# A change to a kernel

A Trainium2 kernel in Tile for eight cores. Each change is traced through the code before it is run; then its result is given, and at the end why.

## The inputs

From the reference program:

~~~python
kernel_name = 'mk_flamingo_gated_d1_seqx_r2_960585'
~~~

The reference program's inputs, by name, type and shape, before any split over the cores:

~~~text
x: bfloat16 [8, 512, 1024]
ctx_2048: bfloat16 [8, 512, 1024]
g_xattn: bfloat16 [1]
g_ffn: bfloat16 [1]
L0_xattn_ssm_kernel: bfloat16 [64, 1024]
L0_xattn_D: bfloat16 [64]
L0_ffn_G: bfloat16 [1024, 8]
L0_ffn_gate_w: bfloat16 [8, 128, 1024]
L0_ffn_up_w: bfloat16 [8, 128, 1024]
L0_ffn_down_w: bfloat16 [8, 1024, 128]
L0_ffn_lora_A: bfloat16 [8, 16, 1024]
L0_ffn_lora_B: bfloat16 [8, 1024, 16]
~~~

## The kernel

This version passes the check below.

~~~python
from concourse import bass, mybir
import concourse.tile as tile
BF = mybir.dt.bfloat16
F32 = mybir.dt.float32
ALU = mybir.AluOpType
ACTF = mybir.ActivationFunctionType
NB = 8
L = 1024
NK = 8
HC = 8
E = 8
GROUP = [list(range(8))]
def input_shard_spec():
    shard = ("core_a", "core_b", "hbm")
    return {
        "x": (None, shard, None),
        "ctx_2048": (None, shard, None),
        "L0_xattn_ssm_kernel": (shard, None),
        "L0_xattn_D": (shard,),
    }
def V(t, off, *dims):
    b = t[:]
    return bass.AP(b.tensor, b.offset + off, [b.ap[0], *[list(d) for d in dims]])
def D_(t, off, *dims):
    b = t[tuple(slice(None) for _ in t.shape)]
    return bass.AP(b.tensor, b.offset + off, [list(d) for d in dims])
def kernel(tc: tile.TileContext, ins: dict, outs: list) -> None:
    nc = tc.nc
    x, ctx = ins["x"], ins["ctx_2048"]
    ssm, Dv = ins["L0_xattn_ssm_kernel"], ins["L0_xattn_D"]
    out = outs[0]
    order = [1, 2, 3, 4, 5, 6, 7, 0]
    from contextlib import ExitStack
    with ExitStack() as st:
        const = st.enter_context(tc.sbuf_pool(name="const", bufs=1))
        xin = st.enter_context(tc.sbuf_pool(name="xin", bufs=1))
        tp_ = st.enter_context(tc.sbuf_pool(name="toep", bufs=1))
        rows = st.enter_context(tc.sbuf_pool(name="rows", bufs=2))
        scr = st.enter_context(tc.sbuf_pool(name="scr", bufs=3))
        kvp = st.enter_context(tc.sbuf_pool(name="kvp", bufs=2))
        small = st.enter_context(tc.sbuf_pool(name="small", bufs=3))
        ffn = st.enter_context(tc.sbuf_pool(name="ffn", bufs=2))
        rec = st.enter_context(tc.sbuf_pool(name="rec", bufs=1))
        ps_y = st.enter_context(tc.psum_pool(name="ps_y", bufs=2))
        ps_m = st.enter_context(tc.psum_pool(name="ps_m", bufs=2))
        ps_f = st.enter_context(tc.psum_pool(name="ps_f", bufs=4))
        ident = const.tile([128, 128], BF, name="ident")
        nc.gpsimd.memset(ident[:], 1.0)
        nc.gpsimd.affine_select(out=ident[:], in_=ident[:], pattern=[[-1, 128]], base=0,
                                channel_multiplier=1, compare_op=ALU.is_equal, fill=0.0)
        flip = const.tile([128, 128], BF, name="flip")
        nc.gpsimd.memset(flip[:], 1.0)
        nc.gpsimd.affine_select(out=flip[:], in_=flip[:], pattern=[[1, 128]], base=-127,
                                channel_multiplier=1, compare_op=ALU.is_equal, fill=0.0)
        ones = const.tile([128, 128], BF, name="ones")
        nc.gpsimd.memset(ones[:], 1.0 / L)
        nhalf = const.tile([128, 1], F32, name="nhalf")
        nc.gpsimd.memset(nhalf[:], -0.5)
        etile = const.tile([128, E], F32, name="etile")
        nc.gpsimd.memset(etile[:], 2.718281828459045)
        xt, ct, tt = {}, {}, {}
        def load_rows(t):
            a, b = order[2 * t], order[2 * t + 1]
            for (src, d, nm) in ((ctx, ct, "ct"), (x, xt, "xt")):
                tl = xin.tile([128, L], BF, name=f"{nm}{t}")
                if b == a + 1:
                    nc.sync.dma_start(out=tl[:], in_=src[:, 8 * a:8 * a + 16, :].rearrange("b s l -> s b l"))
                else:
                    nc.sync.dma_start(out=tl[0:64, :], in_=src[:, 8 * a:8 * a + 8, :].rearrange("b s l -> s b l"))
                    nc.sync.dma_start(out=tl[64:128, :], in_=src[:, 8 * b:8 * b + 8, :].rearrange("b s l -> s b l"))
                d[t] = tl
        def load_toep(h):
            T = tp_.tile([128, L], BF, name=f"T{h}")
            if h:
                nc.sync.dma_start(out=T[:], in_=D_(ssm, h * L - 127, [1, 128], [1, L]))
            else:
                pad = nc.dram_tensor("hpad", [1, 256], BF)
                z = const.tile([1, 256], BF, name="z")
                nc.gpsimd.memset(z[:], 0.0)
                nc.sync.dma_start(out=z[:, 128:256], in_=ssm[0:1, 0:128])
                nc.sync.dma_start(out=pad[:, :], in_=z[:])
                nc.sync.dma_start(out=T[:, 128:L], in_=D_(ssm, 1, [1, 128], [1, L - 128]))
                nc.sync.dma_start(out=T[:, 0:128], in_=D_(pad, 1, [1, 128], [1, 128]))
            tt[h] = T
        def fix_toep(h):
            T = tt[h]
            nc.gpsimd.affine_select(out=T[:, 0:128], in_=T[:, 0:128], pattern=[[1, 128]], base=-127,
                                    channel_multiplier=1, compare_op=ALU.is_ge, fill=0.0)
            nc.vector.scalar_tensor_tensor(out=T[:, 0:128], in0=flip[:], scalar=Dbc[:, h:h + 1],
                                           in1=T[:, 0:128], op0=ALU.mult, op1=ALU.add)
        gv = const.tile([128, 2], BF, name="gv")
        Dbc = const.tile([128, HC], BF, name="Dbc")
        tg = const.tile([128, 2], F32, name="tg")
        warm = const.tile([128, 1], F32, name="warm")
        nc.scalar.activation(warm[:], nhalf[:], ACTF.Silu)
        def load_consts():
            nc.gpsimd.dma_start(out=gv[:, 0:1], in_=D_(ins["g_xattn"], 0, [0, 128], [1, 1]))
            nc.gpsimd.dma_start(out=gv[:, 1:2], in_=D_(ins["g_ffn"], 0, [0, 128], [1, 1]))
            nc.gpsimd.dma_start(out=Dbc[:], in_=D_(Dv, 0, [0, 128], [1, HC]))
            nc.scalar.activation(tg[:], gv[:], ACTF.Tanh)
        Wg = const.tile([128, NK, E * 128], BF, name="Wg")
        Wu = const.tile([128, NK, E * 128], BF, name="Wu")
        Wx = const.tile([128, NK, 144], BF, name="Wx")
        Wd = const.tile([128, E + 1, L], BF, name="Wd")
        lbn = const.tile([128, E, 128], BF, name="lbn")
        gw = ins["L0_ffn_gate_w"][:, :, :].rearrange("e f h -> (e f) h")
        uw = ins["L0_ffn_up_w"][:, :, :].rearrange("e f h -> (e f) h")
        la = ins["L0_ffn_lora_A"][:, :, :].rearrange("e r h -> (e r) h")
        def load_w1():
            nc.sync.dma_start(out=Wx[:, :, 128:136], in_=ins["L0_ffn_G"][:, :].rearrange("(k p) e -> p k e", p=128))
            nc.sync.dma_start(out=lbn[:], in_=ins["L0_ffn_lora_B"][:, :, :].rearrange("e (p q) r -> p e (q r)", p=128))
            nc.sync.dma_start_transpose(out=Wx[:, :, 0:128], in_=la)
            nc.sync.dma_start_transpose(out=Wg[:, :, 0:512], in_=gw[0:512, :])
            nc.sync.dma_start_transpose(out=Wu[:, :, 0:512], in_=uw[0:512, :])
        def load_w2():
            nc.sync.dma_start_transpose(out=Wg[:, :, 512:1024], in_=gw[512:1024, :])
            nc.sync.dma_start_transpose(out=Wu[:, :, 512:1024], in_=uw[512:1024, :])
            for e in range(E):
                nc.sync.dma_start_transpose(out=Wd[:, e:e + 1, :], in_=ins["L0_ffn_down_w"][e, :, :])
        def prep_lora_b():
            ps = ps_m.tile([128, NK, 128], BF, name="m")
            lb2 = scr.tile([128, 8, 128], BF, name="scr")
            nc.gpsimd.tensor_copy(V(lb2, 0, [16, 8], [128, 8], [1, 16]), V(lbn, 0, [128, 8], [16, 8], [1, 16]))
            for q in range(8):
                nc.tensor.transpose(ps[:, q, :], lb2[:, q, :], ident[:])
            nc.scalar.copy(V(Wd, E * L, [8, 128], [1, 8]), V(ps, 0, [1, 128], [128, 8]))
        S = {}
        def prep_rows(t):
            xs, cs = xt[t], ct[t]
            kT = rows.tile([128, 2, NK, 96], BF, name="kT")
            ps = ps_m.tile([128, NK, 128], BF, name="m")
            cr = scr.tile([128, L], BF, name="scr")
            (nc.vector if t == 0 else nc.gpsimd).tensor_copy(cr[:], V(cs, L - 1, [-1, L]))
            for k in range(NK):
                nc.tensor.transpose(ps[:, k, :], cr[:, (7 - k) * 128:(8 - k) * 128], ident[:])
            for h in range(2):
                nc.scalar.copy(kT[:, h, :, 0:64], ps[:, :, h * 64:h * 64 + 64])
                if t == 0:
                    nc.vector.tensor_copy(kT[:, h, :, 64:96], ps[:, :, h * 64:h * 64 + 32])
                else:
                    nc.gpsimd.tensor_copy(kT[:, h, :, 64:96], kT[:, h, :, 0:32])
            stt = small.tile([128, 2, 6], F32, name="bst")
            mv = small.tile([128, 2], F32, name="mv")
            rs = small.tile([128, 1], F32, name="rs")
            for c in range(2):
                nc.vector.bn_stats(stt[:, c, :], xs[:, c * 512:(c + 1) * 512])
            nc.vector.bn_aggr(mv[:], stt[:])
            nc.vector.tensor_scalar(rs[:], mv[:, 1:2], 1e-5, None, ALU.add)
            nc.gpsimd.tensor_tensor(rs[:], rs[:], nhalf[:], ALU.pow)
            nc.vector.tensor_scalar(rs[:], rs[:], tg[:, 0:1], None, ALU.mult)
            qn = scr.tile([128, L], BF, name="scr")
            nc.vector.tensor_scalar(qn[:], xs[:], mv[:, 0:1], rs[:], ALU.subtract, ALU.mult)
            qe = rows.tile([128, 2, NK, 120], BF, name="qe")
            ps2 = ps_m.tile([128, NK, 128], BF, name="m")
            for k in range(NK):
                nc.tensor.transpose(ps2[:, k, :], qn[:, k * 128:(k + 1) * 128], ident[:])
            for h in range(2):
                nc.scalar.copy(qe[:, h, :, 24:88], ps2[:, :, h * 64:h * 64 + 64])
                nc.gpsimd.tensor_copy(qe[:, h, :, 0:24], qe[:, h, :, 64:88])
                nc.gpsimd.tensor_copy(qe[:, h, :, 88:120], qe[:, h, :, 24:56])
            x1T = ffn.tile([128, NK, 128], BF, name="x1T")
            S["row", t] = kT, qe, x1T
        def kvm(i):
            t, hh = divmod(i, 2)
            kT = S["row", t][0]
            kv = kvp.tile([128, NK, 288], BF, name="kv")
            ko = hh * NK * 96
            nc.vector.tensor_tensor(V(kv, 0, [288, NK], [64, 4], [1, 64]),
                                    V(kT, ko, [96, NK], [0, 4], [1, 64]),
                                    V(kT, ko, [96, NK], [8, 4], [1, 64]), ALU.mult)
            nc.vector.tensor_tensor(V(kv, 256, [288, NK], [1, 32]),
                                    V(kT, ko, [96, NK], [1, 32]),
                                    V(kT, ko + 32, [96, NK], [1, 32]), ALU.mult)
            S["kv", i] = kv
        def conv(i):
            T = tt[order[i]]
            kv = S["kv", i]
            ye = kvp.tile([128, NK, 4, 88], BF, name="ye")
            y4 = kvp.tile([128, NK, 32], BF, name="y4")
            b4 = ps_m.tile([128, NK, 32], F32, name="m")
            for d in range(NK):
                nc.tensor.matmul(b4[:, d:NK, :], T[:, d * 128:(d + 1) * 128], kv[:, 0:NK - d, 256:288],
                                 start=d == 0, stop=d == NK - 1)
            nc.scalar.copy(y4[:], b4[:])
            for p in range(4):
                yb = ps_y.tile([128, 2, 256], F32, name="y")
                for d in range(2 * p + 2):
                    lhsT = T[:, d * 128:(d + 1) * 128]
                    if d <= 2 * p:
                        nc.tensor.matmul(yb[:], lhsT, kv[:, 2 * p - d:2 * p - d + 2, 0:256],
                                         start=d == 0, stop=False)
                    else:
                        nc.tensor.matmul(yb[:, 1, :], lhsT, kv[:, 0, 0:256], start=False, stop=True)
                nc.scalar.copy(V(ye, 2 * p * 352 + 24, [352, 2], [88, 4], [1, 64]),
                               V(yb, 0, [256, 2], [64, 4], [1, 64]))
                nc.scalar.copy(V(ye, 2 * p * 352 + 88, [352, 2], [88, 3], [1, 24]),
                               V(yb, 64 + 40, [256, 2], [64, 3], [1, 24]))
            S["y", i] = ye, y4
        def prod(i):
            t, hh = divmod(i, 2)
            qe = S["row", t][1]
            ye, y4 = S["y", i]
            qo = hh * NK * 120
            Z = kvp.tile([128, NK, 8, 64], BF, name="Z")
            nc.vector.tensor_tensor(V(Z, 0, [512, NK], [64, 4], [1, 64]),
                                    V(ye, 24, [352, NK], [88, 4], [1, 64]),
                                    V(qe, qo + 24, [120, NK], [8, 4], [1, 64]), ALU.mult)
            nc.vector.tensor_tensor(V(Z, 256, [512, NK], [32, 2], [1, 32]),
                                    V(y4, 0, [32, NK], [0, 2], [1, 32]),
                                    V(qe, qo + 56, [120, NK], [32, 2], [1, 32]), ALU.mult)
            nc.vector.tensor_tensor(V(Z, 320, [512, NK], [64, 3], [1, 64]),
                                    V(ye, 88 + 16, [352, NK], [80, 3], [1, 64]),
                                    V(qe, qo + 16, [120, NK], [-8, 3], [1, 64]), ALU.mult)
            nc.vector.tensor_tensor(V(Z, 0, [512, NK], [1, 256]), V(Z, 0, [512, NK], [1, 256]),
                                    V(Z, 256, [512, NK], [1, 256]), ALU.add)
            W2 = kvp.tile([128, NK, 2, 64], BF, name="W2")
            nc.vector.tensor_tensor(V(W2, 0, [128, NK], [1, 128]), V(Z, 0, [512, NK], [1, 128]),
                                    V(Z, 128, [512, NK], [1, 128]), ALU.add)
            S["w", i] = W2
        def red(i):
            t, hh = divmod(i, 2)
            x1T = S["row", t][2]
            W2 = S["w", i]
            xb = ps_m.tile([128, NK, 64], F32, name="m")
            nc.tensor.matmul(xb[:], ident[:], W2[:, :, 0, :], start=True, stop=False)
            nc.tensor.matmul(xb[:], ident[:], W2[:, :, 1, :], start=False, stop=False)
            for k in range(NK):
                nc.tensor.matmul(xb[:, k, :], xt[t][:, k * 128:(k + 1) * 128],
                                 ident[:, hh * 64:hh * 64 + 64], start=False, stop=k == NK - 1)
            nc.scalar.copy(x1T[:, :, hh * 64:hh * 64 + 64], xb[:])
        def ffn_a(t):
            x1T = S["row", t][2]
            mean = ps_m.tile([128, 128], F32, name="m")
            for k in range(NK):
                nc.tensor.matmul(mean[:], ones[:], x1T[:, k, :], start=k == 0, stop=k == NK - 1)
            xc = ffn.tile([128, NK, 128], BF, name="xc")
            nc.vector.tensor_tensor(xc[:], x1T[:], V(mean, 0, [0, NK], [1, 128]), ALU.subtract)
            sq = scr.tile([128, NK, 128], BF, name="scr")
            nc.scalar.activation(sq[:], xc[:], ACTF.Square)
            ms = ps_m.tile([128, 137], F32, name="m")
            for k in range(NK):
                nc.tensor.matmul(ms[:, 136:137], sq[:, k, :], ones[:, 0:1], start=k == 0, stop=k == NK - 1)
            for k in range(NK):
                nc.tensor.matmul(ms[:, 0:136], xc[:, k, :], Wx[:, k, 0:136], start=k == 0, stop=k == NK - 1)
            rstd = small.tile([128, 1], F32, name="rstd")
            nc.vector.tensor_scalar(rstd[:], ms[:, 136:137], 1e-5, None, ALU.add)
            nc.gpsimd.tensor_tensor(rstd[:], rstd[:], nhalf[:], ALU.pow)
            lg = small.tile([128, E], F32, name="lg")
            nc.vector.tensor_scalar(lg[:], ms[:, 128:136], rstd[:], None, ALU.mult)
            m8 = small.tile([128, 8], F32, name="m8")
            nc.vector.max(m8[:], lg[:])
            nc.vector.tensor_scalar(lg[:], lg[:], m8[:, 0:1], None, ALU.subtract)
            ex = small.tile([128, E], F32, name="ex")
            nc.gpsimd.tensor_tensor(ex[:], etile[:], lg[:], ALU.pow)
            sm = small.tile([128, 1], F32, name="sm")
            nc.vector.reduce_sum(sm[:], ex[:], axis=mybir.AxisListType.X)
            nc.vector.max(m8[:], ex[:])
            nc.vector.memset(m8[:, 2:8], -1.0)
            wr = small.tile([128, E], F32, name="wr")
            nc.vector.match_replace(wr[:], m8[:], ex[:], 0.0)
            nc.vector.tensor_tensor(wr[:], ex[:], wr[:], ALU.subtract)
            nc.vector.reciprocal(sm[:], sm[:])
            nc.vector.tensor_scalar(sm[:], sm[:], rstd[:], tg[:, 1:2], ALU.mult, ALU.mult)
            nc.vector.tensor_scalar(wr[:], wr[:], sm[:], None, ALU.mult)
            S["ffn", t] = x1T, xc, ms, rstd, wr
        def ffn_b(t):
            x1T, xc, ms, rstd, wr = S["ffn", t]
            gd = ffn.tile([128, (E + 1) * 128], BF, name="gd")
            gT = ffn.tile([128, E + 1, 128], BF, name="gT")
            nc.vector.tensor_tensor(V(gd, E * 128, [16, 8], [1, 16]), V(ms, 0, [16, 8], [1, 16]),
                                    V(wr, 0, [1, 8], [0, 16]), ALU.mult)
            for hf in range(2):
                g = ps_f.tile([128, 512], F32, name="f")
                u = ps_f.tile([128, 512], F32, name="f")
                for k in range(NK):
                    nc.tensor.matmul(g[:], xc[:, k, :], Wg[:, k, hf * 512:hf * 512 + 512],
                                     start=k == 0, stop=k == NK - 1)
                for k in range(NK):
                    nc.tensor.matmul(u[:], xc[:, k, :], Wu[:, k, hf * 512:hf * 512 + 512],
                                     start=k == 0, stop=k == NK - 1)
                sg = ffn.tile([128, 512], BF, name="sg")
                nc.scalar.activation(sg[:], g[:], ACTF.Silu, scale=rstd[:])
                for e in range(4):
                    ee = hf * 4 + e
                    nc.vector.scalar_tensor_tensor(out=gd[:, ee * 128:(ee + 1) * 128], in0=u[:, e * 128:(e + 1) * 128],
                                                   scalar=wr[:, ee:ee + 1], in1=sg[:, e * 128:(e + 1) * 128],
                                                   op0=ALU.mult, op1=ALU.mult)
                n = 4 + hf
                gp = ps_f.tile([128, 5, 128], BF, name="f")
                for e in range(n):
                    nc.tensor.transpose(gp[:, e, :], gd[:, (hf * 4 + e) * 128:(hf * 4 + e + 1) * 128], ident[:])
                nc.scalar.copy(gT[:, hf * 4:hf * 4 + n, :], gp[:, 0:n, :])
            S["g", t] = x1T, gT
        def ffn_c(t):
            x1T, gT = S["g", t]
            ob = ffn.tile([128, L], BF, name="ob")
            for hf in range(2):
                o = ps_f.tile([128, 512], F32, name="f")
                for k in range(4):
                    kk = hf * 4 + k
                    nc.tensor.matmul(o[:, k * 128:(k + 1) * 128], x1T[:, kk, :], ident[:], start=k == 0, stop=False)
                for e in range(E + 1):
                    nc.tensor.matmul(o[:], gT[:, e, :], Wd[:, e, hf * 512:hf * 512 + 512],
                                     start=False, stop=e == E)
                if hf == 0:
                    nc.scalar.copy(ob[:, 0:512], o[:])
                else:
                    nc.vector.tensor_copy(ob[:, 512:1024], o[:])
            send(t, ob)
        def send(t, ob):
            ev = rec.tile([128, 8, L], BF, name="ev")
            with tc.collective(replica_groups=GROUP, shared_outs=[ev[:]], sems=1) as cc:
                (r,) = cc.sems
                inc = cc.remote_dma_broadcast_einops(ev[:], ob[:], remote_sem=r, repeat="R p f -> S p R f")
                cc.wait_inc(r, inc, acquire=[ev[:]])
            a, b = order[2 * t], order[2 * t + 1]
            for r in range(8):
                if b == a + 1:
                    s0 = r * 64 + a * 8
                    nc.sync.dma_start(out=out[:, s0:s0 + 16, :].rearrange("b s l -> s b l"), in_=ev[:, r, :])
                else:
                    for i, h in enumerate((a, b)):
                        s0 = r * 64 + h * 8
                        nc.sync.dma_start(out=out[:, s0:s0 + 8, :].rearrange("b s l -> s b l"),
                                          in_=ev[i * 64:i * 64 + 64, r, :])
        load_rows(0)
        load_consts()
        load_toep(order[0])
        load_toep(order[1])
        load_rows(1)
        load_toep(order[2])
        load_toep(order[3])
        load_w1()
        load_rows(2)
        load_toep(order[4])
        load_toep(order[5])
        load_w2()
        load_rows(3)
        load_toep(order[6])
        load_toep(order[7])
        prep_rows(0)
        fix_toep(order[0])
        kvm(0)
        for i in range(8):
            t, hh = divmod(i, 2)
            if i < 7:
                if hh == 1:
                    prep_rows(t + 1)
                fix_toep(order[i + 1])
                kvm(i + 1)
            conv(i)
            if i == 1:
                prep_lora_b()
            if i >= 1:
                red(i - 1)
            prod(i)
            if i >= 2 and hh == 0:
                ffn_a(t - 1)
            if i >= 3 and hh == 1:
                ffn_b(t - 1)
                ffn_c(t - 1)
        red(7)
        ffn_a(3)
        ffn_b(3)
        ffn_c(3)
~~~

## The check

Each version is built for the chip and then run in the instruction-level simulator with its race detector on. The run must end, and the outputs must be finite and agree with the reference within bounds. A version can fail by a data race, a semaphore race, a deadlock, NaN or inf, wrong values, a read of memory that it has not written, or a refusal by the build. The simulator fills memory that was never written with NaN and refuses most reads of bytes that still belong to an earlier tile. Tile gives a tile its slot at its first write; tiles of one tag take their slots in the order in which the code first writes them, while other ready work may be reordered; a deadlock over slots is found when the kernel is built.

## Change 1, to the kernel above

~~~diff
--- before.py
+++ after.py
@@ -1,5 +1,11 @@
 from concourse import bass, mybir
 import concourse.tile as tile
+from concourse.libnrt import (
+    PhysicalAddress,
+    TRN2_NUM_CORES_PER_NODE,
+    get_dma_mask_from_physical,
+    logical_to_physical_core_id,
+)
 BF = mybir.dt.bfloat16
 F32 = mybir.dt.float32
 ALU = mybir.AluOpType
@@ -24,12 +30,21 @@
 def D_(t, off, *dims):
     b = t[tuple(slice(None) for _ in t.shape)]
     return bass.AP(b.tensor, b.offset + off, [list(d) for d in dims])
+NARM = 4 * TRN2_NUM_CORES_PER_NODE
+def chip(arm):
+    first = arm.logical - arm.logical % 8
+    return [logical_to_physical_core_id(first + r, arm.node_id_4 & 1, trn_type="TRN2") for r in range(8)]
+def to_root(arm):
+    root = chip(arm)[0]
+    me = arm.pa.phys
+    return arm.logical % 8, root, get_dma_mask_from_physical(me, root)
 def kernel(tc: tile.TileContext, ins: dict, outs: list) -> None:
     nc = tc.nc
     x, ctx = ins["x"], ins["ctx_2048"]
     ssm, Dv = ins["L0_xattn_ssm_kernel"], ins["L0_xattn_D"]
     out = outs[0]
-    order = [1, 2, 3, 4, 5, 6, 7, 0]
+    pid = nc.sync.partition_id()
+    order = [2, 3, 4, 5, 6, 7, 0, 1]
     from contextlib import ExitStack
     with ExitStack() as st:
         const = st.enter_context(tc.sbuf_pool(name="const", bufs=1))
@@ -40,7 +55,6 @@
         kvp = st.enter_context(tc.sbuf_pool(name="kvp", bufs=2))
         small = st.enter_context(tc.sbuf_pool(name="small", bufs=3))
         ffn = st.enter_context(tc.sbuf_pool(name="ffn", bufs=2))
-        rec = st.enter_context(tc.sbuf_pool(name="rec", bufs=1))
         ps_y = st.enter_context(tc.psum_pool(name="ps_y", bufs=2))
         ps_m = st.enter_context(tc.psum_pool(name="ps_m", bufs=2))
         ps_f = st.enter_context(tc.psum_pool(name="ps_f", bufs=4))
@@ -306,23 +320,33 @@
                     nc.scalar.copy(ob[:, 0:512], o[:])
                 else:
                     nc.vector.tensor_copy(ob[:, 512:1024], o[:])
-            send(t, ob)
-        def send(t, ob):
-            ev = rec.tile([128, 8, L], BF, name="ev")
-            with tc.collective(replica_groups=GROUP, shared_outs=[ev[:]], sems=1) as cc:
-                (r,) = cc.sems
-                inc = cc.remote_dma_broadcast_einops(ev[:], ob[:], remote_sem=r, repeat="R p f -> S p R f")
-                cc.wait_inc(r, inc, acquire=[ev[:]])
-            a, b = order[2 * t], order[2 * t + 1]
-            for r in range(8):
-                if b == a + 1:
-                    s0 = r * 64 + a * 8
-                    nc.sync.dma_start(out=out[:, s0:s0 + 16, :].rearrange("b s l -> s b l"), in_=ev[:, r, :])
-                else:
-                    for i, h in enumerate((a, b)):
-                        s0 = r * 64 + h * 8
-                        nc.sync.dma_start(out=out[:, s0:s0 + 8, :].rearrange("b s l -> s b l"),
-                                          in_=ev[i * 64:i * 64 + 64, r, :])
+                if t == 3:
+                    send(t, ob, hf * 512, 512)
+            if t < 3:
+                send(t, ob, 0, L)
+        pieces = [(0, 0, L), (1, 0, L), (2, 0, L), (3, 0, 512), (3, 512, 512)]
+        lands = {(t, c0): (i, nc.dram_tensor(f"land{i}", [8, 8, 16, w], BF))
+                 for i, (t, c0, w) in enumerate(pieces)}
+        def send(t, ob, c0, w):
+            slot, land = lands[t, c0]
+            cc = S["cc"]
+            if True:
+                r = cc.sems[slot]
+                for arm in tc.SwitchCoreId([mybir.EngineType.Pool], n=NARM):
+                    me, root, mask = to_root(arm)
+                    pa = PhysicalAddress.from_phys(root)
+                    cc.remote_dma(land[:, me, :, :].rearrange("b s l -> s b l"), ob[:, c0:c0 + w], remote_sem=r,
+                                  pid=pa.pnc, routing_id=pa.rid, dma_engine_mask=mask)
+                    if me == 0:
+                        total = sum(bin(get_dma_mask_from_physical(q, root)).count("1") for q in chip(arm))
+                        cc.wait_inc(r, total, acquire=[land[:, :, :, :]])
+            s0 = order[2 * t] * 8
+            for q in range(2):
+                nc.sync.dma_start(
+                    out=out[4 * q:4 * q + 4, :, c0:c0 + w].rearrange("b (r s) l -> (b r) s l", r=8)[:, s0:s0 + 16, :],
+                    in_=land[4 * q:4 * q + 4, :, :, :].rearrange("b r s l -> (b r) s l"), cond=pid == 0)
+        S["cc"] = st.enter_context(tc.collective(
+            replica_groups=GROUP, shared_outs=[d[:, :, :, :] for _, d in lands.values()], sems=len(pieces)))
         load_rows(0)
         load_consts()
         load_toep(order[0])
~~~

### Trace

1. The hunks in order.
 - Imports: address and engine-mask helpers from `concourse.libnrt`.
 - `NARM`, `chip`, `to_root`: per arm, a rank `arm.logical % 8`, the group's first core as root, and a DMA engine mask.
 - `pid = nc.sync.partition_id()`. `order` becomes `[2,3,4,5,6,7,0,1]`, which moves heads, Toeplitz tiles and row offsets.
 - Pool `rec` is removed, and with it the 16 KiB per partition tile `ev`.
 - `ffn_c`: `t` of 0 to 2 sends once at full width. `t == 3` sends one half per `hf`.
 - `send`: a broadcast into SBUF `ev` becomes a remote DMA into DRAM `land{i}` of the root, with semaphore `cc.sems[slot]`. Two conditional DMAs then go from `land` to `out`.
 - One collective with five shared outputs and five semaphores is opened ahead of the loads.

2. New order in the loads. The pairs are (2,3), (4,5), (6,7), (0,1), and `b == a + 1` holds for each, so every `load_rows` takes the single-DMA branch. Rows 16:32, 32:48, 48:64 and 0:16 of the 64 local rows are read. Head 0 is now `order[6]`, so the branch with `hpad` and `z` runs at `load_toep(order[6])`, and its tile is filled before `fix_toep(order[6])`. Head 1 uses offset 1024 - 127 = 897, up to 897 + 127 + 1023 = 2047, inside its own and head 0's rows. Compute indexes `tt[order[i]]`, while `fix_toep` uses the head for `Dbc`. The order change closes.

3. Does each name exist before its use? `send`, `pieces` and `lands` are defined before the loop that calls `ffn_c`. `S["cc"]` is assigned before `load_rows(0)`. `lands` has the keys (0,0), (1,0), (2,0), (3,0), (3,512). The calls pass c0 of 0 for `t < 3` and `hf * 512` for `t == 3`, so all five keys are hit once each, slots 0 to 4.

4. Layout of a send. `ob` has partition p = s*8 + b, from the load `"b s l -> s b l"`. The destination `land[:, me, :, :].rearrange("b s l -> s b l")` is [16, 8, w], walked s, then b, then l. It pairs with 128 partitions of w elements in the same order, so the element counts agree: 16*8*1024 = 131072 for pieces 0 to 2, and 65536 for the halves. `ob` keeps its partitions in dim 0; only the DRAM side is rearranged. DMA may write DRAM, and no PSUM operand appears.

5. Layout of the final copy. `out` has 8 batches and 512 rows: the old code used `r * 64 + a * 8`. The rearrangement gives r=8, s=64, and (b r) merges because 512 = 8*64. For t=0, `s0` = 16, and rows 16:32 of each block receive rank r's piece. For t=2, `s0` = 48, rows 48:64. For t=3, `s0` = 0, rows 0:16, columns 0:512 and then 512:1024. With q of 0 and 1, batches 0:4 and 4:8 are covered, each side being [32, 16, w]. Together the pieces cover every row and column once.

6. Can one increment meet two waits? Each slot's semaphore receives one transfer from each of eight ranks and has one `cc.wait_inc(r, total, ...)`. `total` sums the set bits of the mask from each `q` in the chip to the root, the same function that each sender uses for its own mask. The Trainium skill's DMA page says that a participating engine posts +1 after its data, and that only the full count shows that the data landed. The wait is for the sum over all senders, so early increments of one cannot stand for missing ones of another. How the builder turns a mask into increments is not printed, but the code counts both sides alike.

7. Who orders `land` before the copies? On the root, `acquire=[land[:, :, :, :]]` stands in the Pool arm with `me == 0`, and the Sync DMAs read `land` afterwards. The acquire is an access of the same tensor, so Tile gives Sync a wait on it. On other ranks no arm acquires, and `cond=pid == 0` keeps their copies from moving bytes, so their unwritten `land` is not read.

8. Is a peer allowed to write `land` early? The collective declares all five tensors shared at entry, and nothing in the kernel touches them before their sends. Each is used once, so the old reuse of the single `ev` slot has no successor hazard here.

9. Can the long collective deadlock? The root's Pool stalls in its wait for piece 0 until all ranks send. Those ranks' sends need their own compute and the entry handshake, but no later root work. After `t=0` the root's Pool does `prep_rows` work late at worst. The non-root ranks do not wait at all. `st` closes the collective first, as it was entered last.

10. Is `ob` overwritten while it is still read? Tag `ob` has two slots. `t=2` takes the slot of `t=0`, and its first write must follow the release of the earlier remote read, which is an accessor of the tile. For `t=3` the first half is sent while VectorE writes columns 512:1024, disjoint bytes. Whether `cc.remote_dma` tracks its local read is not shown; the operand is passed as an ordinary source.

11. Transposes beside remote writes. The Trainium skill's hang page describes a cycle of writes between cores. Here every data write points at the root and no rank is written back by it, so the payload closes no cycle.

12. What becomes of `out` on ranks 1 to 7? Before, every core wrote all of `out`; now only partition 0 does. If the check reads every core's `out`, the seven others hold unwritten memory, hence NaN. The printed lines do not say which core's output is compared. The gather to a root with a deliberate `cond` is complete for core 0.

13. Weighing. Layout, counts, slots and the root's ordering all close. The riskiest new access is the Sync read of `land`, closed by `wait_inc(r, total, acquire=...)` with a separate semaphore for each piece. The remaining doubts are the unwritten `out` on non-root cores and the unseen mask accounting. Neither is shown to fail, so the forecast is a pass.

Verdict before the run: it passes the check (chance of passing: 66 in 100).

### Result

The version failed with a data race.

~~~text
   bass_rust.RaceCondition: Serialization hazard on a cycle of cores: each core sends the next a remote DMA, all can be in flight at once, and on each core one crossbar transpose can be in flight together with the DMA that arrives and the one it sends.
   core 0 > core 1: I-152 (complete once core 1's semaphore $255 >= 8); core 1's transpose I-196 (complete once core 1's semaphore $110 >= 64)
   core 1 > core 0: I-152 (complete once core 0's semaphore $255 >= 8); core 0's transpose I-196 (complete once core 0's semaphore $110 >= 64)
~~~

## Trying a fix

The message names a two-core cycle. I-152 on core 0 completes at core 1's semaphore $255 >= 8, and I-152 on core 1 at core 0's; each core's transpose I-196, complete at its own $110 >= 64, can overlap both. Eight counts before any payload are likely the collective's ready signals. Change 1 enters the collective ahead of `load_rows(0)`, so these precede every `dma_start_transpose` of `load_w1` and `load_w2`, and no line orders them. Step 11 counted payload only; semaphore writes also close a cycle. A repair must let each core signal only after its own transposes complete. Opening the one collective at the first `send`, called by `ffn_c(0)` after all loads, restores the position of the passing kernel's first collective and keeps five slots.

~~~diff
--- before.py
+++ after.py
@@ -330,4 +330,7 @@
         def send(t, ob, c0, w):
             slot, land = lands[t, c0]
+            if "cc" not in S:
+                S["cc"] = st.enter_context(tc.collective(
+                    replica_groups=GROUP, shared_outs=[d[:, :, :, :] for _, d in lands.values()], sems=len(pieces)))
             cc = S["cc"]
             if True:
@@ -346,6 +349,4 @@
                     out=out[4 * q:4 * q + 4, :, c0:c0 + w].rearrange("b (r s) l -> (b r) s l", r=8)[:, s0:s0 + 16, :],
                     in_=land[4 * q:4 * q + 4, :, :, :].rearrange("b r s l -> (b r) s l"), cond=pid == 0)
-        S["cc"] = st.enter_context(tc.collective(
-            replica_groups=GROUP, shared_outs=[d[:, :, :, :] for _, d in lands.values()], sems=len(pieces)))
         load_rows(0)
         load_consts()
~~~

All transposes now stand before the ready signals in the code, and Tile serializes transposes against remote sends, as it did in the passing kernel. A core that signals then has no transpose left, so no cycle of cores remains. The handshake comes later but still precedes the first remote DMA. Slots, totals and space are unchanged. What may still show is a fault hidden by the first: the mask count, or the outputs on cores 1 to 7. Chance of passing: 77 in 100.

The patched version passed the check.

The run confirms that opening the one collective at the first `send` ends the reported cycle and that no second fault fails the check; the patched version was not run on a chip. What the eight counts are is not printed. Every `cc.remote_dma` goes to the root, however, so the reported write from core 0 to core 1 cannot be payload, and only the collective's own signals are left. The try's "must let each core signal only after its own transposes complete" is too strict: any order that keeps the signals and the transposes from closing a cycle would do. The patch cures the fault and keeps the gather, its five slots and both halves of `t == 3`. Opening after `load_w2()` is another candidate, untested.

## Why change 1 failed

The rule is in the message and in the Trainium skill's page on hangs: remote writes that close a cycle of cores, those that only raise a semaphore included, must stay apart from the crossbar transposes of those cores. Before the change the first collective was opened inside `send`, behind all the transposes in the code. A chip could be harmed: the page reports a hard DMA hang on trn2 for this overlap, measured with writes that carry data; this kernel was not run there.

The trace in hindsight. Step 11 stopped short. Its sentence "no rank is written back by it, so the payload closes no cycle" holds for the payload, but it left the collective's signals out, though step 9 had itself named an "entry handshake", and the page it cited counts writes that only raise a semaphore. The diff showed the rest: the collective is entered just above `load_rows(0)`, while the earlier kernel opened its own inside `send`.

Step 9 is also false: `cc.wait_inc` by default executes nothing, so "The root's Pool stalls in its wait" does not happen; only the core's later accesses of `land`, and the end of the kernel, wait for the count. Its "The non-root ranks do not wait at all" contradicts the handshake that the same step says their sends need.

Step 13 carried the omission of step 11 on: its remaining doubts leave out the entry signals beside the transposes. Step 8 looked at the entry only for buffer reuse. Step 12 raised unwritten `out` on other cores; the patched version has the same `cond=pid == 0` and passes, so the check does not object to it. The mask accounting that step 6 left unseen is likewise unchanged in the patched version.

To carry over. When a change moves the opening of a collective in a kernel with DMA transposes, list the semaphore-only writes of its entry as well as the payload. Then ask whether writes that can be in flight at once close a cycle of cores, or of the core pairs that share an SEngine, while the transposes run, and find the order that rules it out.
